# A change to a kernel

A Trainium2 kernel in raw Bass. Each change is traced through the code before it is run; then its result is given, and at the end why.

## The inputs

From the reference program:

~~~python
kernel_name = 'mk_gnn_preln_d4_gnn_r32_783b6a'
~~~

The reference program's inputs, by name, type and shape:

~~~text
x: float32 [3125, 160]
src: int32 [100000]
dst: int32 [100000]
edge_attr_10: float32 [100000, 10]
edge_attr_3: float32 [100000, 3]
edge_attr_4: float32 [100000, 4]
edge_attr_64: float32 [100000, 64]
edge_attr_8: float32 [100000, 8]
node_vec1: float32 [3125, 1]
L0_gnn_W_skip0: float32 [64, 96]
L0_gnn_W_skip1: float32 [32, 32]
L0_gnn_W_nl0: float32 [64, 64]
L0_gnn_W_nl1: float32 [32, 32]
L0_gnn_W_fc1: float32 [64, 64]
L0_gnn_W_fc2: float32 [64, 224]
L0_gnn_W_out_s: float32 [96, 96]
L0_gnn_W_out_v: float32 [128, 32]
L1_gnn_W_si0: float32 [64, 64]
L1_gnn_W_si1: float32 [32, 32]
L1_gnn_W_l1_0: float32 [64, 64]
L1_gnn_W_l1_1: float32 [32, 32]
L1_gnn_W_l2_00: float32 [64, 64]
L1_gnn_W_l2_10: float32 [32, 64]
L1_gnn_W_l2_01: float32 [64, 32]
L1_gnn_W_l2_11: float32 [32, 32]
L1_gnn_W_fc1: float32 [10, 100]
L1_gnn_W_fc2: float32 [100, 192]
L2_gnn_W1: float32 [64, 64]
L2_gnn_W2: float32 [32, 64]
L2_gnn_W3: float32 [64, 32]
L2_gnn_W4: float32 [32, 32]
L2_gnn_W5: float32 [32, 32]
L2_gnn_Ws: float32 [64, 64]
L2_gnn_Wv: float32 [32, 32]
L3_gnn_W_sc_s: float32 [64, 64]
L3_gnn_W_sc_v: float32 [32, 32]
L3_gnn_W1_s: float32 [64, 64]
L3_gnn_W1_v: float32 [32, 32]
L3_gnn_W2_s: float32 [96, 64]
L3_gnn_W2_v: float32 [96, 32]
L3_gnn_W3: float32 [96, 1]
L3_gnn_fcW1: float32 [8, 64]
L3_gnn_fcW2: float32 [64, 192]
~~~

## The kernel

This version passes the check below. Parts that the changes do not touch are left out, as marked.

~~~python
import math
from contextlib import ExitStack
import concourse.bass as bass
from concourse import mybir
F32 = mybir.dt.float32
I32 = mybir.dt.int32
I16 = mybir.dt.int16
BF16 = mybir.dt.bfloat16
ALU = mybir.AluOpType
ACT = mybir.ActivationFunctionType
AX_X = mybir.AxisListType.X
DVE, POOL, SP, ACTIVATION = mybir.EngineType.DVE, mybir.EngineType.Pool, mybir.EngineType.SP, mybir.EngineType.Activation
TENSOR = mybir.EngineType.PE
P = 128
NODES, EDGES = 3125, 100000
S0, V1 = 64, 32
NF = S0 + 3 * V1
BLOCKS = -(-NODES // P)
NPAD = BLOCKS * P
BIN = 32
BINS = NPAD // BIN
PAD_NODE = -(-NODES // BIN) * BIN
COLS = -(-EDGES // P)
GT = 8
FULL_BINS = PAD_NODE // BIN
MAX_TILES = (EDGES + FULL_BINS * (P - 1)) // P + 1
HALF = GT // 2
GROUPS = -(-MAX_TILES // GT)
TILES = GROUPS * GT
SLOTS = TILES * P
CHUNK = 23
# ... lines 32 to 38 left out
PRODS = 4
# ... lines 40 to 46 left out
R2, R3 = math.sqrt(2.0), math.sqrt(3.0)
# ... lines 48 to 57 left out
BANK = 512
WORK = 2 * PRODS * 320 + 2 * 1024
assert WORK >= 2 * PRODS * 416 + 2 * 512
PREP_FROM = SEGMENTS[2]
# ... lines 62 to 66 left out
RECORD = 4
LAG_FL = LAG_SC + 1
RECORDS = (GROUPS + 1) * PAIRS
# ... lines 70 to 78 stand in the diff
    return not is_static(v) or 0 <= v < n
class Signal:
    def __init__(self, sem, base):
        self.sem, self.base = sem, base
def wait(eng, signal, value):
    if is_static(value) and value <= 0:
        return
    if isinstance(signal, Signal):
        eng.wait_ge(signal.sem, value + signal.base)
    else:
        eng.wait_ge(signal, value)
# ... lines 90 to 106 left out
class Layer:
    def __init__(self, n):
# ... lines 109 to 111 left out
        self.width = 256 if n == 0 else 160
        self.wcols = 224 if n == 0 else 192
        self.chunks = [(0, 128), (128, 256)] if n == 0 else [(0, 64), (64, 160)] if n == 2 else [(0, 96), (64, 160)]
        self.out = {0: 192, 1: 160, 2: 160, 3: 161}[n]
        self.tab_side = 96 if n == 0 else 64
        self.lag_sc = LAG_SC if self.mlp else 0
        self.lag_fl = LAG_FL
# ... lines 119 to 170 stand in the diff
        sizes = NORM_BATCHES.get(n, ())
        self.batches = [(sum(sizes[:i]), sum(sizes[:i + 1])) for i in range(len(sizes))]
        self.root = {b + 1: i for i, (a, b) in enumerate(self.batches)}
# ... lines 174 to 180 left out
        self.count = (max(self.normed) + 3 if n in (0, 2) else max(self.normed) + 1) if n < 3 else BLOCKS + 2
    def blocks(self, step, lag):
        return self.normed.get(step - lag, [])
def gnn_program(nc, t):
    ctx = ExitStack()
    with ctx:
        def sb(name, shape, dt=F32):
            return ctx.enter_context(nc.sbuf_tensor(name, shape, dt))
        def sem(name):
            return ctx.enter_context(nc.semaphore(name))
# ... lines 191 to 203 left out
        acc = sb("acc", [P, BINS * 256])
        ident = sb("ident", [P, P])
# ... lines 206 to 210 left out
        wsum = {0: sb("wsum_0", [P, 2, 4, LAYERS[0].out])}
        tail = BINS * 256
        for n in (1, 2, 3):
            tail -= 8 * LAYERS[n].out
# ... lines 215 to 221 stand in the diff
        guide_at = onehot_at + 2 * GT * BIN
        assert guide_at % (2 * GT) == 0
        guide = acc[0:1, guide_at:guide_at + RECORDS * RECORD].bitcast(I32)
        index_at = guide_at + RECORDS * RECORD
        index_cols = -(-COLS // RING_COLS) * RING_COLS
        index = acc[:, index_at:index_at + index_cols].bitcast(I32)
# ... lines 228 to 231 left out
        w2s, w2v = sb("w2s", [96, S0]), sb("w2v", [96, 96])
# ... lines 233 to 239 left out
        def hid_t(n, q):
            each = 1024 if n == 1 else 512
            at = 2 * PRODS * LAYERS[n].row + each * q
            return work[:, at:at + each]
        table = work[:, 0:BLOCKS * NF]
        sumT = [gath[q][:, :, :].rearrange("p t c -> p (t c)")[:, 0:1024].rearrange("p (c m) -> p c m", c=2) for q in range(2)]
# ... lines 246 to 252 left out
        psum = ctx.enter_context(nc.psum_tensor("bank", [P, 8 * BANK], F32))
        pb = [psum[:, BANK * i:BANK * i + BANK] for i in range(8)]
        def bank(i, p, a, b):
            return pb[i][0:p, a:b]
# ... lines 257 to 321 left out
        s_lf = sem("s_lf")
# ... lines 323 to 364 left out
        s_e = [signals("rows0 rows1" + (" zero" if n else " ef0 ef1") + (" tr tc m1 hid w prod" if n != 2 else ""), n) for n in range(4)]
        s_c = [signals({0: "t1 sig t2"}.get(n, ""), n) for n in range(4)]
        in_lane = [16 * len(range(j, COLS, LANES)) for j in range(LANES)]
        by_column = [s_e[n] for n in COMPACT]
        for names, where, each in (("bn mean h side", s_p[1:], BLOCKS), ("ht hts m tab", (s_p[1], s_p[3]), BLOCKS),
                                   ("oh", s_e, GROUPS), ("sel", s_e, 2 * GROUPS), ("key", s_e[1:], GROUPS), ("td", s_p[1:], 16 * STORES),
# ... lines 371 to 377 stand in the diff
                    where[i][k] = Signal(shared, each * i)
        steps = [NodeSteps(n) for n in range(4)]
# ... lines 380 to 385 left out
        s_fold = sem("s_fold")
        s_apart = {e: sem(f"s_apart_{e}") for e in ("pool", "pe", "dve", "sp")}
        s_fin = sem("s_fin")
        NODE_LOADS = 4
        WRITTEN = 5
        s_last = sem("s_last")
        s_trig = sem("s_trig")
        s_rotated = sem("s_rotated")
        s_out = sem("s_out")
        loads = []
        for half in range(2):
            loads.append((w1[0][64 * half:64 * half + 64, 64 * half:64 * half + 64], t["L0_gnn_W_fc1"]))
            loads.append((w2[0][64 * half:64 * half + 64, half, :], t["L0_gnn_W_fc2"]))
            loads.append((w2[3][64 * half:64 * half + 64, half, :], t["L3_gnn_fcW2"]))
        for i in range(4):
            loads.append((w1[1][32 * i + B_10:32 * i + B_10 + 10, i, :], t["L1_gnn_W_fc1"]))
# ... lines 402 to 408 left out
        for n, (ts, tv, ks, kv) in {0: ("L0_gnn_W_nl0", "L0_gnn_W_nl1", "L0_gnn_W_skip0", "L0_gnn_W_skip1"),
# ... lines 410 to 413 left out
            for i in range(3):
                loads.append((wpv[n][32 * i:32 * i + 32, 32 * i:32 * i + 32], t[tv]))
                loads.append((wpv[n][32 * i:32 * i + 32, 96 + 32 * i:128 + 32 * i], t[kv]))
        loads.append((w2s[0:S0, :], t["L2_gnn_Ws"]))
        for i in range(3):
            loads.append((w2v[32 * i:32 * i + 32, 32 * i:32 * i + 32], t["L2_gnn_Wv"]))
# ... lines 420 to 429 stand in the diff
        def rows_b(q):
            return rows[q][:, :, :].rearrange("p t c -> p (t c)")[:, 0:GT * B_W]
        def scratch(i):
            return small[:, i, :]
# ... lines 434 to 452 left out
        def _(sp):
# ... lines 454 to 502 left out
            def edge_rows(n):
# ... lines 504 to 511 left out
                def features(g, q):
# ... lines 513 to 525 left out
                if n:
                    sp.wait_ge(s_placed, 1)
                    wait(sp, s_e[n - 1]["sel"], 2 * GROUPS)
                    if not LAYERS[n - 1].compact:
                        wait(sp, s_e[n - 1]["arrived_tiles"], 2 * GROUPS)
                    if LAYERS[n - 1].mlp:
                        wait(sp, s_e[n - 1]["tr"], GROUPS)
# ... lines 533 to 599 left out
        def _(pool):
# ... lines 601 to 735 left out
            for n in range(4):
                L, S = LAYERS[n], s_e[n]
                if n:
                    clear = -(-BINS * L.width // STORES)
                    def cleared(i, n=n, L=L, S=S, clear=clear):
                        a, b = clear * i, min(clear * (i + 1), BINS * L.width)
                        wait(pool, s_c[n - 1]["trn"], -(-b // (4 * LAYERS[n - 1].width)))
# ... lines 743 to 750 left out
                    elif n == 2:
                        for j in range(BLOCKS):
# ... lines 753 to 755 left out
                            pool.tensor_tensor(xj(j), xj(j), table[:, j * NF:(j + 1) * NF], ALU.add).then_inc(s_p[2]["side"].sem, 1)
# ... lines 757 to 760 left out
                if n == 1:
                    wait(pool, s_c[0]["trn"], BLOCKS)
                    pool.memset(acc[:, tail:], 0.0).then_inc(s_lz, 1)
# ... lines 764 to 768 left out
                if n:
                    wait(pool, s_e[n - 1]["sc"], TILES)
                def landed_tile(k, S=S):
                    if k >= 0:
                        wait(pool, S[f"gt{k % LANES}"], 16 * (k // LANES + 1))
                        if k % HALF == HALF - 1:
                            pool.sem_inc(S["arrived_tiles"].sem, 1)
                def gather_tile(k, n=n, S=S):
# ... lines 777 to 779 left out
                    if k % HALF == 0:
                        wait(pool, S["prod"], (k + HALF - 2 * GT) // 2)
                    landed_tile(k - IN_FLIGHT)
                    first, w = GT * 64 + A_IDX - A_SH, A_W - A_SH
                    at = rows[q][:, :, :].rearrange("p t c -> p (t c)")[:, u * w + first:u * w + first + 1].bitcast(I32)
                    pool.indirect_dma_start(gath[q][:, u, :], None, table_dram[n][:, :],
                                            bass.IndirectOffsetOnAxis(ap=at, axis=0)).then_inc(S[f"gt{k % LANES}"].sem, 16)
                def landed_column(k, S=S):
                    if k >= 0:
                        wait(pool, S[f"gc{k % LANES}"], 16 * (k // LANES + 1))
                        if k % HALF == HALF - 1 or k == COLS - 1:
                            pool.sem_inc(S["arrived"].sem, k % HALF + 1)
                def gather_columns(r, n=n, S=S):
# ... lines 793 to 796 left out
                    for u in range(min(RING_COLS, COLS - RING_COLS * r)):
                        k = RING_COLS * r + u
                        if u % HALF == 0 and r:
                            wait(pool, S["sc"] if n == 2 else S["prod"], free[u // HALF] & TILE_MASK)
                            pool.sem_inc(s_apart["pool"], 1)
                        landed_column(k - IN_FLIGHT)
                        pool.indirect_dma_start(gath_all[:, u, :], None, table_dram[n][:, :],
                                                bass.IndirectOffsetOnAxis(ap=index[:, k:k + 1], axis=0)).then_inc(S[f"gc{k % LANES}"].sem, 16)
# ... lines 805 to 809 left out
                else:
                    pool.wait_ge(s_nodes_of, 16 * NODE_LOADS)
                    for r in range(-(-COLS // RING_COLS)):
                        gather_columns(r)
                    for k in range(COLS - IN_FLIGHT, COLS):
                        landed_column(k)
            wait(pool, s_p[3]["side"], BLOCKS)
            for i in range(STORES - 1):
                pool.wait_ge(s_trig, 2 * i + 2)
                a, b = ENDS[i], ENDS[i + 1]
                conv = acc[:, a * 4 * NF:b * 4 * NF].rearrange("p (j c) -> p j c", j=b - a)[:, :, 1:NF + 1]
                sc = side[:, a * 192:b * 192].rearrange("p (j c) -> p j c", j=b - a)[:, :, 0:NF]
                xs = x[:, a * NF:b * NF].rearrange("p (j c) -> p j c", j=b - a)
                cosine, sine = (small[:, k, a:b].unsqueeze(2).to_broadcast([P, b - a, NF]) for k in (4, 5))
                pool.tensor_tensor(sc, sc, sine, ALU.mult).then_inc(s_rotated, 1)
                pool.tensor_tensor(conv, conv, cosine, ALU.mult).then_inc(s_rotated, 1)
                pool.wait_ge(s_rotated, 3 * i + 1)
                pool.tensor_tensor(xs, xs, sc, ALU.add).then_inc(s_rotated, 1)
                pool.wait_ge(s_rotated, 3 * i + 3)
                pool.tensor_tensor(xs, xs, conv, ALU.add).then_inc(s_fin, 1)
        @block.scalar
        def _(act):
# ... lines 832 to 840 left out
            def complete(c, half, q):
                wait(act, s_stage[1][q], half * 16 + 16)
                st = stage[1][q].rearrange("p (u c) -> p u c", c=B_W)
                at = bass.ds(c * CHUNK, CHUNK)
                act.activation(st[:, :, B_IDX:B_IDX + 1].bitcast(I32), key_i[0][:, at].unsqueeze(2),
                               ACT.Copy).then_inc(s_fill[1], 1)
                act.activation(st[:, :, B_KEY:B_KEY + 1], key_i[1][:, at].unsqueeze(2), ACT.Copy).then_inc(s_fill[1], 1)
            def prep_first():
                S = s_p[0]
                wait(act, S["var"], 1)
                act.activation(scratch(4), scratch(4), ACT.Sqrt).then_inc(S["root"].sem, 1)
                wait(act, S["rstd"], 1)
                def body(j, half, q):
# ... lines 854 to 857 left out
                    if within(j - 2, BLOCKS):
                        wait(act, S["m"], j - 1)
                        wait(act, S[f"td{q}"], half * 16 - 16)
                        act.activation(trow[q][:, :], bank(6 + q, P, 0, NF), ACT.Copy).then_inc(S["tab"].sem, 1)
# ... lines 862 to 865 left out
            def fill(c, half, q):
                wait(act, s_stage[0][q], half * 16 + 16)
                st = stage[0][q].rearrange("p (u c) -> p u c", c=A_W)
                at = bass.ds(c * CHUNK, CHUNK)
                act.activation(st[:, :, A_SH:A_SH + 3],
                               sh[:, bass.ds(c * (3 * CHUNK), 3 * CHUNK)].rearrange("p (u c) -> p u c", c=3),
                               ACT.Copy).then_inc(s_fill[0], 1)
                act.activation(st[:, :, A_IDX:A_IDX + 1].bitcast(I32), key_i[1][:, at].unsqueeze(2),
                               ACT.Copy).then_inc(s_fill[0], 1)
                act.activation(st[:, :, A_KEY:A_KEY + 1], key_f[:, at].unsqueeze(2), ACT.Copy).then_inc(s_fill[0], 1)
                act.activation(pos_r[q], pos_i[0][:, at], ACT.Copy).then_inc(s_fill[0], 1)
# ... lines 877 to 896 left out
            def fill_and_prep(c, half, q):
                fill(c, half, q)
                step, at = (c - PREP_FROM) * 2, (c - PREP_FROM)
# ... lines 900 to 909 left out
            for n in range(4):
# ... lines 911 to 915 left out
                def turned(g, S=S, tcols=tcols):
                    wait(act, S["tr"], g + 1)
                    act.activation(attrT[:, 0:tcols], bank(0, P, 0, tcols), ACT.Copy).then_inc(S["tc"].sem, 1)
                def hidden(g, q, n=n, S=S, hrows=hrows):
# ... lines 920 to 922 left out
                    else:
                        parts = 4 if n == 1 else 2
# ... lines 925 to 929 left out
                def select(g, h, q, n=n, L=L, S=S):
                    if h == 0:
                        wait(act, S["oh"], g + 1)
                        wait(act, S["sc"], g * GT - GT)
# ... lines 934 to 942 left out
                def body(g, half, q, L=L, turned=turned, hidden=hidden, select=select):
# ... lines 944 to 946 left out
                    if L.mlp and within(g + 1, GROUPS):
                        turned(g + 1)
                    select(g, 1, q)
                if L.mlp:
# ... lines 951 to 976 stand in the diff
                    act.activation(small[:, RSTD, a:b], moments[:, a:b, 1], ACT.Sqrt, bias=small[:, 9, 0:1]).then_inc(T["root"].sem, 1)
                def normed(j, n=n, T=T):
                    wait(act, T["rstd"], 1 + next(i for i, (a, b) in enumerate(steps[n].batches) if a <= j < b))
# ... lines 980 to 988 left out
                def turn_h(j, T=T):
                    wait(act, T["ht"], j + 1)
                    wait(act, T["m"], j - 1)
                    act.activation(hT[j % 2][0:96, :], bank(6, 96, 0, 256), ACT.Copy).then_inc(T["hts"].sem, 1)
                def tabled(j, T=T):
                    wait(act, T["m"], j + 1)
                    act.activation(table[:, j * NF:(j + 1) * NF], bank(7, P, 0, NF), ACT.Copy,
                                   scale=attr[:, j:j + 1]).then_inc(T["tab"].sem, 1)
                def sines(i):
                    act.wait_ge(s_trig, 2 * i + 1)
                    part = slice(ENDS[i], ENDS[i + 1])
# ... lines 1000 to 1007 stand in the diff
                        root(steps[n].root[s])
                    if n in (0, 2):
# ... lines 1010 to 1018 left out
        def _(dve):
# ... lines 1020 to 1025 left out
            def statistics():
# ... lines 1027 to 1036 left out
                dve.scalar_tensor_tensor(out=scratch(4), in0=scratch(3), scalar=0.25, in1=scratch(4),
                                         op0=ALU.mult, op1=ALU.add).then_inc(S["var"].sem, 1)
# ... lines 1039 to 1060 left out
            def vectors(i, step):
# ... lines 1062 to 1066 left out
                elif step == 1:
                    dve.tensor_reduce(norm[:, a:b], squares.rearrange("p (e c) -> p e c", c=3), AX_X, ALU.add).then_inc(s_sq, 1)
# ... lines 1069 to 1077 left out
            def count(o):
# ... lines 1079 to 1084 left out
            def bases(o):
# ... lines 1086 to 1113 left out
                for lo, hi in zip(cuts, cuts[1:]):
                    at = lo // BANK
                    dve.scalar_tensor_tensor(out=base[o][0:BINS, lo:hi], in0=prefix[0:BINS, lo:hi], scalar=first_slot[0:BINS, 0:1],
                                             in1=bank(at, BINS, lo - at * BANK, hi - at * BANK),
                                             op0=ALU.add, op1=ALU.subtract).then_inc(s_base[o], 1)
            def tiles(o):
# ... lines 1120 to 1125 left out
                if o == 0:
                    dve.tensor_scalar(tab[:, :, 0], tile_bin, -1.0, None, ALU.add).then_inc(s_tiletab, 1)
# ... lines 1128 to 1170 left out
            def rank(o, lo, hi):
                first = marked[0]
                for b in range(BINS + AHEAD):
                    if b < BINS:
                        mark(o, b, lo, hi)
                    if b >= AHEAD:
# ... lines 1177 to 1180 left out
                        dve.copy_predicated(pos_f[:, lo:hi], mask, bank(4 + r % PREFIXES, P, 0, hi - lo)).then_inc(s_pick, 1)
# ... lines 1182 to 1211 left out
            dve.tensor_reduce(falls, norm, AX_X, ALU.add).then_inc(s_falls, 1)
# ... lines 1213 to 1230 left out
            for n in range(4):
# ... lines 1232 to 1245 left out
                if n == 2:
                    dve.wait_ge(s_lw, 16 * len(late))
# ... lines 1248 to 1272 stand in the diff
                        r = rows_a(q)[1]
                        key, e0, e1 = r[:, :, A_KEY - A_SH], None, r[:, :, 0:3]
# ... lines 1275 to 1287 left out
                    wait(dve, S["sc"], g * GT - GT)
                    dve.tensor_tensor(hot, nodes, key.unsqueeze(2).to_broadcast([P, GT, BIN]),
                                      ALU.is_equal).then_inc(S["oh"].sem, 1)
                def flush(i, u, bins, n=n, L=L, S=S):
                    b = (u - L.lag_fl) % 2
                    wait(dve, S["sc"], i * 2 - (2 * L.lag_fl - 2))
                    for h in range(2):
                        wait(dve, S["fl"], i * 2 - (2 * L.lag_fl - h))
                        sums = acc[:, bass.ds(bins[h] * L.width, L.width)]
                        dve.tensor_tensor(sums, sums, bank(6 + b, P, 256 * h, 256 * h + L.width),
                                          ALU.add).then_inc(S["fl"].sem, 1)
                def products(i, g, u, half, q, record, n=n, L=L, S=S):
                    nv = (L.wcols - 128) // V1
                    if L.compact:
                        wait(dve, S["w"], i + 1)
                        wait(dve, S["arrived"], (record[3] & COLUMN_MASK) + 1)
                        for h in range(2):
                            at_bank, first = weight_place(n, u, h)
                            wt = pb[at_bank][:, first:first + L.wcols]
                            one, at = ring_column(record[2 + h]), (2 * u + h) * L.row
# ... lines 1308 to 1317 left out
                    if 2 * u % HALF == 0:
                        wait(dve, S["arrived_tiles"], g * 2 + (2 * u // HALF + 1))
# ... lines 1320 to 1322 left out
                    two = gath[q][:, 2 * u:2 * u + 2, :]
                    at = u * (2 * L.row)
# ... lines 1325 to 1334 left out
                def edges(g, half, q, n=n, L=L, o=o, select=select, flush=flush, products=products):
# ... lines 1336 to 1339 left out
                    for u in range(PAIRS):
# ... lines 1341 to 1345 left out
                        if L.mlp and within(i, TILES // 2):
# ... lines 1347 to 1349 left out
                        if is_static(g) and g == GROUPS and u == L.lag_fl - 1:
                            break
# ... lines 1352 to 1377 stand in the diff
                    if n == 1:
                        dve.scalar_tensor_tensor(out=xj(j), in0=po[:, 0:NF], scalar=small[:, 6, j:j + 1],
                                                 in1=xj(j), op0=ALU.mult, op1=ALU.add).then_inc(C["ev"].sem, 1)
                    elif n == 2:
                        dve.scalar_tensor_tensor(out=xj(j), in0=po[:, 0:NF], scalar=0.0, in1=xj(j),
                                                 op0=ALU.max, op1=ALU.add).then_inc(C["ev"].sem, 1)
                    elif n == 3:
                        dve.tensor_scalar(acc[:, j * (4 * NF):j * (4 * NF) + NF + 1], po[:, 0:NF + 1],
                                          attr[:, j:j + 1], 1 / math.sqrt(960.0), ALU.mult, ALU.mult).then_inc(C["ev"].sem, 1)
                    else:
                        dve.scalar_tensor_tensor(out=tmp[q][:, :], in0=po[:, 0:192], scalar=1 / 32.0, in1=sj(j),
                                                 op0=ALU.mult, op1=ALU.add).then_inc(C["t1"].sem, 1)
                def gated(j, C=C):
# ... lines 1391 to 1398 left out
                    dve.tensor_tensor(xj(j), xj(j), trow[q][:, :], ALU.add).then_inc(C["ev"].sem, 1)
                def normal(j, C=C, T=T):
                    wait(dve, C["ev"], j + 1)
# ... lines 1402 to 1404 left out
                def guess(i, T=T):
# ... lines 1406 to 1410 left out
                    dve.tensor_scalar(y, y, -1.0, float(0x5f3759df), ALU.mult, ALU.add).then_inc(T["guess"].sem, 1)
# ... lines 1412 to 1417 left out
                def aside(j, n=n, T=T):
                    wait(dve, T["tab"], j + 1)
                    if n == 0:
                        dve.scalar_tensor_tensor(out=xj(j), in0=bank(7, P, NF, 2 * NF), scalar=attr[:, j:j + 1], in1=xj(j),
                                                 op0=ALU.mult, op1=ALU.add).then_inc(T["side"].sem, 1)
# ... lines 1423 to 1425 left out
                def angles(i):
                    a, b = ENDS[i], ENDS[i + 1]
                    big = 12582912.0
                    conv = acc[:, a * 4 * NF:b * 4 * NF].rearrange("p (j c) -> p j c", j=b - a)
                    angle, turns = small[:, 2, a:b], small[:, 3, a:b]
                    wait(dve, s_c[3]["ev"], b)
# ... lines 1432 to 1441 left out
                    dve.tensor_scalar(turns, turns, -1.0, math.pi / 2, ALU.mult, ALU.add).then_inc(s_trig, 1)
                def turned_out(i):
                    a, b = ENDS[i], ENDS[i + 1]
                    conv = acc[:, a * 4 * NF:b * 4 * NF].rearrange("p (j c) -> p j c", j=b - a)
                    sc = side[:, a * 192:b * 192].rearrange("p (j c) -> p j c", j=b - a)[:, :, 0:NF]
                    xs = x[:, a * NF:b * NF].rearrange("p (j c) -> p j c", j=b - a)
                    cosine, sine = small[:, 4, a:b], small[:, 5, a:b]
                    dve.wait_ge(s_trig, 2 * i + 2)
                    shape = [P, b - a, NF]
                    link(dve.tensor_tensor(sc, sc, sine.unsqueeze(2).to_broadcast(shape), ALU.mult))
                    link(dve.tensor_tensor(xs, xs, sc, ALU.add))
# ... lines 1453 to 1458 stand in the diff
                    wait(dve, s_p[2]["side"], BLOCKS)
                if n == 1:
                    link(dve.tensor_scalar(small[:, 6, :], attr[:, :], 0.125 / math.sqrt(96.0), None, ALU.mult))
                for s in range(steps[n].count):
                    if s < BLOCKS:
                        turn_sums(s)
# ... lines 1465 to 1483 left out
        def _(pe):
            pe.wait_ge(s_const, 1)
            def prep_first():
                S = s_p[0]
                ns = LAYERS[0].tab_side
                def body(j, half, q):
                    if within(j, BLOCKS):
# ... lines 1491 to 1493 left out
                        pe.transpose(bank(4 + q, 96, 0, 128), hbuf[q][:, 64:NF], ident[:, :]).then_inc(S["ht"].sem, 1)
                    if within(j - 1, BLOCKS):
# ... lines 1496 to 1501 left out
                        ws, wv = wps[0][0:64, :], wpv[0]
# ... lines 1503 to 1505 left out
                        pe.matmul(bank(r, P, ns, 96 + ns), hv, wv[:, 96:192], start=False, stop=True,
                                  skip_group_check=True).then_inc(S["m"].sem, 1)
                pipeline(pe, BLOCKS, 3, 2, 1, body)
            used, ranked = [0], [0]
            def count(o):
# ... lines 1511 to 1529 left out
            def rows_of_tiles(o):
                pe.wait_ge(s_tiletab, o + 1)
                count = 4 if o else 1
                for c in range(TCOLS):
                    at = P * (c % 4)
                    ins = pe.matmul(bank(c // 4, count, at, at + P), tab[:, c, 0:count], ident[:, :], start=True, stop=True,
                                    skip_group_check=True)
# ... lines 1537 to 1540 left out
            def turn_keys():
                pe.wait_ge(s_flat, 1)
                for c in range(TCOLS):
                    rows = min(P, COLS - c * P)
                    at = P * (c % 4)
                    ins = pe.transpose(bank(c // 4, P, at, at + rows), flat_index[0:rows, P * c:P * c + P], ident[0:rows, 0:rows])
                ins.then_inc(s_turned, 1)
            def rank(o, lo, hi):
                for b in range(BINS):
# ... lines 1550 to 1552 left out
                    pe.matmul(out, tri_h, marks[used[0] % MARKS][:, 0:hi - lo], start=True, stop=False).then_inc(s_used, 1)
# ... lines 1554 to 1581 left out
            for n in range(4):
                L, S, C = LAYERS[n], s_e[n], s_c[n]
                if n:
                    wait(pe, s_c[n - 1]["ev"], BLOCKS)
                if n != 2:
                    wait(pe, s_p[n]["side"], BLOCKS)
                    wait(pe, s_p[n]["tab"], BLOCKS)
# ... lines 1589 to 1610 stand in the diff
                    if n == 0:
                        for p in range(4):
                            i = pe.transpose(bank(0, P, 128 * p, 128 * p + 128), rows_a(q)[0][:, 128 * p:128 * p + 128], ident[:, :])
                    else:
                        for p in range(2):
                            i = pe.transpose(bank(0, P, 128 * p, 128 * p + 128), rows_b(q)[:, 128 * p:128 * p + 128], ident[:, :])
# ... lines 1617 to 1650 left out
                def sums(i, g, u, half, q, n=n, L=L, S=S):
# ... lines 1652 to 1662 left out
                    wait(pe, S["fl"], i * 2 - (2 * L.lag_sc + 2 * RING - 2))
                    for h in range(2):
# ... lines 1665 to 1669 left out
                        else:
                            a = t * L.row
                            pe.matmul(out, sel[qv][:, t, 96:224], work[:, a + NF:a + NF + L.width], start=True, stop=False,
                                      skip_group_check=True)
                            ins = pe.matmul(bank(6 + b, P, 256 * h, 256 * h + NF), sel[qv][:, t, 0:128],
                                            work[:, a:a + NF], start=False, stop=True, skip_group_check=True)
                        ins.then_inc(S["sc"].sem, 1)
# ... lines 1677 to 1694 left out
                    hidden(0)
                written_out(GROUPS, 1 if L.mlp else 0, edges)
                wait(pe, S["fl"], TILES)
# ... lines 1698 to 1721 stand in the diff
                    wait(pe, T["hts"], j)
                    pe.transpose(bank(6, 96, 0, 128), hbuf[j % 2][:, 0:96], ident[:, :])
                    pe.transpose(bank(6, 96, 128, 256), hbuf[j % 2][:, 64:NF], ident[:, :]).then_inc(T["ht"].sem, 1)
                def prepare(j, n=n, T=T):
# ... lines 1726 to 1728 left out
                    both = bank(7, P, 0, 2 * NF).rearrange("p (w c) -> p w c", w=2)
                    pe.matmul(both[:, :, 0:S0], hT[j % 2][0:96, 0:128], wps[n + 1][:, :].rearrange("p (w c) -> p w c", w=2),
                              start=True, stop=True, skip_group_check=True)
# ... lines 1732 to 1739 stand in the diff
                        for j in steps[n].blocks(s, 2):
                            prepare(j)
                        for j in steps[n].blocks(s, 1):
                            turn_h(j)
_WEIGHTS = ["L0_gnn_W_skip0", "L0_gnn_W_skip1", "L0_gnn_W_nl0", "L0_gnn_W_nl1", "L0_gnn_W_fc1", "L0_gnn_W_fc2",
            "L0_gnn_W_out_s", "L0_gnn_W_out_v", "L1_gnn_W_si0", "L1_gnn_W_si1", "L1_gnn_W_l1_0", "L1_gnn_W_l1_1",
# ... lines 1746 to 1751 left out
def kernel(**inputs):
# ... lines 1753 to 1763 left out
    order = _feature_order(np)
# ... lines 1765 to 1784 left out
~~~

## The check

Each version is built for the chip and then run in the instruction-level simulator with its race detector on. The run must end, and the outputs must be finite and agree with the reference within bounds. A version can fail by a data race, a semaphore race, a deadlock, NaN or inf, wrong values, a read of memory that it has not written, or a refusal by the build. The simulator fills memory that was never written with NaN and refuses most reads of bytes that still belong to an earlier tile.

## Change 1, to the kernel above

~~~diff
--- before.py
+++ after.py
@@ -70,9 +70,9 @@
 TILE_MASK, COLUMN_MASK = 1023, 1023
 assert TILES <= TILE_MASK and COLS <= COLUMN_MASK
 HALVES = -(-COLS // HALF)
-IN_FLIGHT = 3
+IN_FLIGHT = 4
 LANES = 4
-assert IN_FLIGHT < LANES and GT % LANES == 0 and HALF % LANES == 0
+assert IN_FLIGHT <= LANES and GT % LANES == 0 and HALF % LANES == 0
 def is_static(v):
     return isinstance(v, int)
 def within(v, n):
@@ -119,52 +119,61 @@
         self.compact = n in COMPACT
         self.row = 416 if n == 0 else 320
 LAYERS = [Layer(n) for n in range(4)]
+def slot(features):
+    return features // 4, features % 4
 def sum_weights(n):
     put = []
+    def add(name, a, features, kind, col, factor=1.0):
+        put.append((name, a, a + V1, *slot(features), V1 * kind, col, factor))
     if n == 0:
-        put.append(("L0_gnn_W_out_s", 0, 64, 0, 0, 0, 0, 1.0))
+        for h in range(2):
+            add("L0_gnn_W_out_s", V1 * h, h, 0, 0)
         for i in range(3):
-            put.append(("L0_gnn_W_out_v", 64, 96, 0 if i < 2 else 1, 0, (64, 96, 0)[i], 96 + 32 * i, 1.0))
-            put.append(("L0_gnn_W_out_s", 64, 96, 0, 1 + i, 32 * i, 0, 1.0))
-            put.append(("L0_gnn_W_out_v", 0, 64, 1, 1 + i, 64, 96 + 32 * i, 1.0))
+            add("L0_gnn_W_out_v", 64, 2 + i, 0, 96 + 32 * i)
+            add("L0_gnn_W_out_s", 64, i, 1 + i, 0)
+            for h in range(2):
+                add("L0_gnn_W_out_v", V1 * h, 6 + h, 1 + i, 96 + 32 * i)
             for j in range(3):
                 if j != i:
-                    sign = 1.0 if i == (j + 1) % 3 else -1.0
-                    put.append(("L0_gnn_W_out_v", 96, 128, 0 if j == 0 else 1, 1 + i, (96, 0, 32)[j],
-                                96 + 32 * (3 - i - j), sign))
+                    add("L0_gnn_W_out_v", 96, 3 + j, 1 + i, 96 + 32 * (3 - i - j), 1.0 if i == (j + 1) % 3 else -1.0)
         return put
     if n == 2:
-        put.append(("L2_gnn_W1", 0, 64, 0, 0, 0, 0, 1.0))
+        for h in range(2):
+            add("L2_gnn_W1", V1 * h, h, 0, 0)
         for i in range(3):
-            put.append(("L2_gnn_W4", 0, 32, 1, 0, 32 * i, 64 + 32 * i, 1.0))
-            put.append(("L2_gnn_W3", 0, 64, 0, 1 + i, 0, 64 + 32 * i, 1.0))
-            put.append(("L2_gnn_W2", 0, 32, 1, 1 + i, 32 * i, 0, 1.0 / R3))
+            add("L2_gnn_W4", 0, 2 + i, 0, 64 + 32 * i)
+            add("L2_gnn_W2", 0, 2 + i, 1 + i, 0, 1.0 / R3)
+            for h in range(2):
+                add("L2_gnn_W3", V1 * h, h, 1 + i, 64 + 32 * i)
             for j in range(3):
                 if j != i:
-                    sign = 1.0 if i == (j + 1) % 3 else -1.0
-                    put.append(("L2_gnn_W5", 0, 32, 1, 1 + i, 32 * j, 64 + 32 * (3 - i - j), sign / R2))
+                    add("L2_gnn_W5", 0, 2 + j, 1 + i, 64 + 32 * (3 - i - j), (1.0 if i == (j + 1) % 3 else -1.0) / R2)
         return put
     if n == 1:
         ws, wv, o = (("L1_gnn_W_l2_00", 0), ("L1_gnn_W_l2_10", 0)), (("L1_gnn_W_l2_01", 0), ("L1_gnn_W_l2_11", 0)), 0
     else:
         ws, wv, o = (("L3_gnn_W2_s", 0), ("L3_gnn_W2_s", 64)), (("L3_gnn_W2_v", 0), ("L3_gnn_W2_v", 64)), 1
-        put.append(("L3_gnn_W3", 0, 64, 0, 0, 0, 0, 1.0))
-    put.append((ws[0][0], 0, 64, 0, 0, 0, o, 1.0))
-    for i, (k, r) in enumerate(((1, 0), (1, 64), (0, 64))):
-        put.append((wv[0][0], 0, 64, 0, k, r, o + 64 + 32 * i, 1.0))
-        put.append((wv[1][0], wv[1][1], wv[1][1] + 32, 1, 0, 32 * i, o + 64 + 32 * i, 1.0))
-        put.append((ws[1][0], ws[1][1], ws[1][1] + 32, 1, 1, 32 * i, o, 1.0))
+    for h in range(2):
+        add(ws[0][0], V1 * h, h, 0, o)
         if n == 3:
-            put.append(("L3_gnn_W3", 64, 96, 1, 1, 32 * i, 0, 1.0))
+            add("L3_gnn_W3", V1 * h, h, 0, 0)
+    for i in range(3):
+        for h in range(2):
+            add(wv[0][0], V1 * h, h, 1 + i, o + 64 + 32 * i)
+        add(wv[1][0], wv[1][1], 2 + i, 0, o + 64 + 32 * i)
+        add(ws[1][0], ws[1][1], 2 + i, 1 + i, o)
+        if n == 3:
+            add("L3_gnn_W3", 64, 2 + i, 1 + i, 0)
     return put
 def sum_products(n):
     if n == 0:
-        return [(0, 0, 128, 0, 160), (1, 0, 128, 160, 192), (0, 1, 128, 0, 96), (0, 2, 128, 0, 192), (0, 3, 128, 0, 160),
-                (1, 1, 128, 96, 192), (1, 2, 128, 96, 160), (1, 3, 128, 96, 192)]
-    if n == 2:
-        return [(0, 0, 128, 0, 96), (0, 1, 128, 96, 160)] + [(i // 4, i % 4, 128, 0, 160) for i in (2, 3, 4)]
-    o = 1 if n == 3 else 0
-    return [(0, 0, 128, 0, o + 160), (0, 1, 128, o + 64, o + 128), (1, 0, 96, o + 64, o + 160), (1, 1, 96, 0, o + 64)]
+        spans = [(0, 96), (0, 96), (0, 128), (128, 192), (96, 192), (96, 160), (96, 192), (96, 192)]
+    elif n == 2:
+        spans = [(0, NF)] * 5
+    else:
+        o = 1 if n == 3 else 0
+        spans = [(0, o + NF)] * 2 + [(0, o + 96 + V1 * i) for i in range(3)]
+    return [(*slot(i), lo, hi) for i, (lo, hi) in enumerate(spans)]
 NORM_BATCHES = {0: (3,) * 7 + (2, 1, 1), 1: (1,) * BLOCKS, 2: (1,) * BLOCKS}
 class NodeSteps:
     def __init__(self, n):
@@ -215,7 +224,7 @@
             wsum[n] = acc[:, tail:tail + 8 * LAYERS[n].out].rearrange("p (c k o) -> p c k o", c=2, k=4)
         first_node = acc[:, BINS * LAYERS[1].width:BINS * LAYERS[1].width + TCOLS * P]
         fold_at = BINS * LAYERS[1].width + TCOLS * P
-        turned_w = acc[:, fold_at:fold_at + 8 * 192].rearrange("p (i c r) -> p i c r", i=8, c=2)
+        turned_w = acc[:, fold_at:fold_at + 5 * 2 * P].rearrange("p (i c r) -> p i c r", i=5, c=2)
         onehot_at = fold_at + 8 * 192
         assert tail >= onehot_at + 2 * GT * BIN
         onehot = [acc[:, onehot_at + GT * BIN * q:onehot_at + GT * BIN * (q + 1)].rearrange("p (t b) -> p t b", t=GT) for q in range(2)]
@@ -371,7 +380,7 @@
                                    ("gt0 gt1 gt2 gt3", s_e[0:1], 0), ("arrived_tiles", s_e[0:1], 0),
                                    ("gc0", by_column, in_lane[0]), ("gc1", by_column, in_lane[1]), ("gc2", by_column, in_lane[2]),
                                    ("gc3", by_column, in_lane[3]), ("arrived", by_column, COLS),
-                                   ("sc fl", s_e, TILES), ("trn ca cd big ev", s_c, BLOCKS)):
+                                   ("sc fl", s_e, TILES), ("trn big ev", s_c, BLOCKS)):
             for k in names.split():
                 shared = sem(f"s_{k}")
                 for i in range(len(where)):
@@ -420,10 +429,6 @@
         def sum_factors(n):
             return [(wsum[n][r:r + b - a, c, k, col:col + t[name].shape[1]], f)
                     for name, a, b, c, k, r, col, f in sum_weights(n) if f != 1.0]
-        def by_bin(a):
-            return a.rearrange("p (b k m) -> p k b m", b=4, k=4)
-        def by_kind(a):
-            return a.rearrange("p (k b m) -> p k b m", b=4, k=4)
         def rows_a(q):
             flat = rows[q][:, :, :].rearrange("p t c -> p (t c)")
             return flat[:, 0:GT * 64], flat[:, GT * 64:GT * A_W].rearrange("p (t c) -> p t c", t=GT)
@@ -951,26 +956,6 @@
                     turned(0)
                 written_out(GROUPS, 0, body)
                 T = s_p[n + 1] if n < 3 else None
-                def turn_sums(j, n=n, L=L, C=C):
-                    q, at = j % 2, 2 * (j % 2)
-                    wait(act, C["trn"], j + 1)
-                    wait(act, C["big"], j - 1)
-                    if n % 2:
-                        turned = by_bin(bank(at, S0, 0, 512))
-                        act.activation(by_kind(sumT[q][0:S0, 0, :])[:, 0:2], turned[:, 0:2], ACT.Copy)
-                        for k in range(2):
-                            i = act.activation(by_kind(sumT[q][S0:P, 0, :])[:, k], turned[:, 3 - k], ACT.Copy)
-                        i.then_inc(C["ca"].sem, 1)
-                    elif n == 2:
-                        turned, packed = by_bin(bank(at, S0, 0, 512)), sumT[q].rearrange("p c m -> p (c m)")[:, 0:256]
-                        for h in range(2):
-                            i = act.activation(packed[S0 * h:S0 * h + S0, :].rearrange("p (k b m) -> p k b m", k=2, b=4),
-                                               turned[:, h:4:2], ACT.Copy)
-                        i.then_inc(C["ca"].sem, 1)
-                    else:
-                        a, b = L.chunks[0]
-                        act.activation(by_kind(sumT[q][0:b - a, 0, :]), by_bin(bank(at, b - a, 0, 512)),
-                                       ACT.Copy).then_inc(C["ca"].sem, 1)
                 def root(i, n=n, T=T):
                     a, b = steps[n].batches[i]
                     wait(act, T["mean"], b)
@@ -1000,8 +985,6 @@
                     act.activation(scratch(4)[:, part], scratch(2)[:, part], ACT.Sin)
                     act.activation(scratch(5)[:, part], scratch(3)[:, part], ACT.Sin).then_inc(s_trig, 1)
                 for s in range(steps[n].count):
-                    if s < BLOCKS:
-                        turn_sums(s)
                     if n == 3 and s in ENDS[1:]:
                         sines(ENDS.index(s) - 1)
                     if n and s in steps[n].root:
@@ -1248,25 +1231,17 @@
                     for m, f in sum_factors(2):
                         ins = dve.tensor_scalar(m, m, f, None, ALU.mult)
                     ins.then_inc(s_lf, 1)
-                    for i in range(4):
+                    pack = wsum[2].rearrange("p c k o -> p (c k) o")
+                    for i in range(3):
+                        count = min(2, 5 - 2 * i)
                         dve.wait_ge(s_fold, i + 1)
-                        ins = dve.tensor_copy(turned_w[0:96, 2 * i:2 * i + 2, :, :],
-                                              bank(i, 96, 0, 384).rearrange("p (i c r) -> p i c r", i=2, c=2))
-                        ins.then_inc(s_lf, 1)
-                    pack = wsum[2].rearrange("p c k o -> p (c k) o")
-                    for i in range(4):
-                        dve.wait_ge(s_fold, i + 5)
-                        two = bank(i, 96, 0, 320).rearrange("p (i o) -> p i o", i=2)
-                        if i < 2:
-                            for h in range(2):
-                                ins = dve.tensor_copy(pack[S0 * h:S0 * h + S0, i, :], two[0:S0, h, :])
-                        elif i == 2:
-                            dve.tensor_copy(pack[0:96, 2, :], two[:, 1, :])
-                            for k in range(3):
-                                ins = dve.tensor_copy(pack[96:P, 2 + k, :], two[V1 * k:V1 * k + V1, 0, :])
-                        else:
-                            ins = dve.tensor_copy(pack[0:96, 3:5, :], two)
-                        ins.then_inc(s_lf, 1)
+                        dve.tensor_copy(turned_w[0:96, 2 * i:2 * i + count, :, :],
+                                        bank(i, 96, 0, 256 * count).rearrange("p (i c r) -> p i c r", i=count, c=2)).then_inc(s_lf, 1)
+                    for i in range(3):
+                        count = min(2, 5 - 2 * i)
+                        dve.wait_ge(s_fold, i + 4)
+                        dve.tensor_copy(pack[:, 2 * i:2 * i + count, :],
+                                        bank(i, P, 0, NF * count).rearrange("p (i o) -> p i o", i=count)).then_inc(s_lf, 1)
                 def select(g, half, q, n=n, L=L, S=S):
                     wait(dve, S[f"rows{q}"], (half + 1) * 16)
                     if L.rowsA:
@@ -1352,26 +1327,12 @@
                 select(0, 0, 0)
                 written_out(GROUPS, 1, edges)
                 T = s_p[n + 1] if n < 3 else None
-                def turn_sums(j, n=n, L=L, C=C):
-                    q, at = j % 2, 2 * (j % 2) + 1
-                    wait(dve, C["trn"], j + 1)
+                def turn_sums(j, L=L, C=C):
+                    parts = L.width // V1
                     wait(dve, C["big"], j - 1)
-                    if n % 2:
-                        dve.tensor_copy(by_kind(sumT[q][0:96, 1, :])[:, 0], by_bin(bank(at, 96, 0, 512))[:, 0])
-                        for i in range(3):
-                            part = slice(V1 * i, V1 * i + V1)
-                            ins = dve.tensor_copy(by_kind(sumT[q][part, 1, :])[:, 1], by_bin(pb[at][part, 0:512])[:, 1 + i])
-                        ins.then_inc(C["cd"].sem, 1)
-                    elif n == 2:
-                        packed = sumT[q].rearrange("p c m -> p (c m)")[:, 256:640]
-                        dve.tensor_copy(packed[0:96, :].rearrange("p (k b m) -> p k b m", k=3, b=4), by_bin(bank(at, 96, 0, 512))[:, 1:4])
-                        for i in range(3):
-                            ins = dve.tensor_copy(packed[96:P, P * i:P * i + P].rearrange("p (b m) -> p b m", b=4),
-                                                  by_bin(pb[at][V1 * i:V1 * i + V1, 0:512])[:, 0])
-                        ins.then_inc(C["cd"].sem, 1)
-                    else:
-                        a, b = L.chunks[1]
-                        dve.tensor_copy(by_kind(sumT[q][0:b - a, 1, :]), by_bin(bank(at, b - a, 0, 512))).then_inc(C["cd"].sem, 1)
+                    dve.transpose(sumT[j % 2].rearrange("p c m -> p (c m)")[:, 0:parts * P],
+                                  acc[:, 4 * j * L.width:4 * (j + 1) * L.width].rearrange("p (i k f) -> p k i f", i=4, f=V1)
+                                  ).then_inc(C["trn"].sem, 1)
                 def update(j, n=n, C=C):
                     po, q = pb[4 + j % 2], j % 2
                     wait(dve, C["big"], j + 1)
@@ -1453,6 +1414,7 @@
                     link(dve.tensor_tensor(conv[:, :, 1:NF + 1], conv[:, :, 1:NF + 1],
                                            cosine.unsqueeze(2).to_broadcast(shape), ALU.mult))
                     dve.tensor_tensor(xs, xs, conv[:, :, 1:NF + 1], ALU.add).then_inc(s_last, 1)
+                wait(dve, S["fl"], TILES)
                 if n == 0:
                     link(dve.memset(small[:, 9, :], EPS))
                 if n == 2:
@@ -1589,22 +1551,22 @@
                 else:
                     pe.wait_ge(s_nodes_of, 16 * NODE_LOADS)
                     pe.wait_ge(s_lf, 1)
-                    for i in range(8):
-                        w = wsum[2][0:96, i // 4, i % 4, :]
+                    for i in range(5):
+                        w = wsum[2][:, i // 4, i % 4, :]
                         for c in range(2):
-                            a = (i % 2) * 192 + 96 * c
-                            ins = pe.transpose(bank(i // 2, 96, a, a + 96), w[:, 64 * c:64 * c + 96], ident[0:96, 0:96])
-                        if i % 2:
+                            a = (i % 2) * 256 + 128 * c
+                            ins = pe.transpose(bank(i // 2, 96, a, a + P), w[:, 64 * c:64 * c + 96], ident[:, :])
+                        if i % 2 or i == 4:
                             ins.then_inc(s_fold, 1)
-                    for i in range(8):
+                    for i in range(5):
                         if i % 2 == 0:
                             pe.wait_ge(s_lf, 2 + i // 2)
                         a = (i % 2) * NF
-                        pe.matmul(bank(i // 2, 96, a, a + S0), turned_w[0:96, i, 0, :], w2s[:, :], start=i % 2 == 0, stop=True,
+                        pe.matmul(bank(i // 2, P, a, a + S0), turned_w[0:96, i, 0, :], w2s[:, :], start=i % 2 == 0, stop=True,
                                   skip_group_check=True)
-                        ins = pe.matmul(bank(i // 2, 96, a + S0, a + NF), turned_w[0:96, i, 1, :], w2v[:, :], start=False, stop=True,
+                        ins = pe.matmul(bank(i // 2, P, a + S0, a + NF), turned_w[0:96, i, 1, :], w2v[:, :], start=False, stop=True,
                                         skip_group_check=True)
-                        if i % 2:
+                        if i % 2 or i == 4:
                             ins.then_inc(s_fold, 1)
                 def turn(g, half, q, n=n, S=S):
                     wait(pe, S[f"ef{q}" if n == 0 else f"rows{q}"], (half + 1) * 16)
@@ -1698,24 +1660,15 @@
                 if n:
                     pe.wait_ge(s_lw, 16 * len(late))
                 if n == 2:
-                    pe.wait_ge(s_lf, 9)
+                    pe.wait_ge(s_lf, 7)
                 order = sum_products(n)
                 T = s_p[n + 1] if n < 3 else None
-                def turn_sums(j, L=L, C=C):
-                    wait(pe, C["ca"], j - 1)
-                    wait(pe, C["cd"], j - 1)
-                    for c, (a, b) in enumerate(L.chunks):
-                        for i in range(4):
-                            at = (4 * j + i) * L.width
-                            ins = pe.transpose(bank(2 * (j % 2) + c, b - a, 128 * i, 128 * i + 128), acc[:, at + a:at + b], ident[:, :])
-                    ins.then_inc(C["trn"].sem, 1)
                 def products(j, n=n, C=C, order=order):
-                    wait(pe, C["ca"], j + 1)
-                    wait(pe, C["cd"], j + 1)
+                    wait(pe, C["trn"], j + 1)
                     wait(pe, C["t1"] if n == 0 else C["ev"], j - 1)
-                    for i, (c, k, rr, lo, hi) in enumerate(order):
-                        ins = pe.matmul(bank(4 + j % 2, P, lo, hi), sumT[j % 2][0:rr, c, 128 * k:128 * k + 128],
-                                        wsum[n][0:rr, c, k, lo:hi], start=(i == 0), stop=(i == len(order) - 1), skip_group_check=True)
+                    for i, (c, k, lo, hi) in enumerate(order):
+                        ins = pe.matmul(bank(4 + j % 2, P, lo, hi), sumT[j % 2][:, c, 128 * k:128 * k + 128],
+                                        wsum[n][:, c, k, lo:hi], start=(i == 0), stop=(i == len(order) - 1), skip_group_check=True)
                     ins.then_inc(C["big"].sem, 1)
                 def turn_h(j, T=T):
                     wait(pe, T["h"], j + 1)
@@ -1732,8 +1685,6 @@
                     pe.matmul(both[:, :, S0:NF], hT[j % 2][0:96, 128:256], wpv[n + 1][:, :].rearrange("p (w c) -> p w c", w=2),
                               start=False, stop=True, skip_group_check=True).then_inc(T["m"].sem, 1)
                 for s in range(steps[n].count):
-                    if s < BLOCKS:
-                        turn_sums(s)
                     if 0 <= s - 1 < BLOCKS:
                         products(s - 1)
                     if n in (0, 2):
~~~

### Trace

1. Hunks in order.
- `IN_FLIGHT` goes 3 to 4 with `LANES` 4, and the assert is relaxed. Touches `gt0..3` and `gc0..3`.
- `slot`, `sum_weights` and `sum_products` place weights as 32-row pieces at row `V1 * kind` of slot (features//4, features%4).
- `turned_w` becomes 5x2x128 columns.
- The `ca` and `cd` semaphores go; `by_bin` and `by_kind` go.
- ScalarE's `turn_sums` and its call go.
- VectorE's layer 2 fold takes 3 + 3 copies.
- VectorE's `turn_sums` becomes one `dve.transpose` from `acc` to `sumT`, incrementing `trn`.
- VectorE gains `wait(dve, S["fl"], TILES)`.
- TensorE's fold takes five slots, `s_lf` 9 becomes 7, its `turn_sums` goes, and `products` waits on `trn`.

2. Can two gathers share a lane? Gather k first calls `landed_tile(k - 4)`, which waits lane k%4 for 16*((k-4)//4+1). At k=4 that is lane 0 at 16, before lane 0's second gather. At k=17 it is lane 1 at 64, which counts k=1, 5, 9, 13. One DMA per semaphore is outstanding at a time. The Trainium skill's DMA page asks for one semaphore per in-flight slot, and this keeps it.

3. Could the later landing starve VectorE and deadlock? `arrived_tiles` rises when k%4 is 3. Before the `prod` wait of k=16 the last landed tile is 11, so the count is 3. The wait is prod >= (16+4-16)//2 = 2, pairs 0 and 1, needing a count of 1. With three in flight tile 12 had landed too, but 12%4 is 0 and raised nothing. For columns, `arrived` at a multiple-of-four k likewise stands at k-4 in both versions. The column drain `range(COLS - IN_FLIGHT, COLS)` follows the constant. The tile drain and `RING_COLS` are in lines left out.

4. What does the transpose put where? The Vector page says 32x32 blocks are transposed independently, so data stays in its partition quadrant. A row of `acc` is kind*32 + node, as `by_bin` had "(b k m)" on the transposed side. The input is viewed as group k, bin i, feature f. The output at partition 32*kind+f, column 128*k+32*i+node is the sum of feature 32k+f. Layer 0 has 256/32 = 8 parts, 1024 columns, exactly `sumT`'s width; the others have 5, 640 columns. `products` reads column 128*k of chunk c, 512*c+128*k, which is `slot`.

5. Do the weights follow? Layer 0: old `W_out_v` for kind 0 sat in features 64, 96, 128, now groups 2+i. Old `W_out_s` 64:96 sat at chunk 0 row 32*i, now group i, kind 1+i. The 64-row piece at chunk 1 row 64 is features 192:256, now groups 6 and 7. The cross terms at features 96, 128, 160 are groups 3+j. Signs and columns are unchanged.
Layers 1 and 3: old packing gave (1,0), (1,64), (0,64) = kinds 1, 2, 3, since `turned[:, 3 - k]` put kind 3 in slot 0 and kind 2 in slot 1. The new kind is 1+i. Chunk 1 began at feature 64, so 32*i there is group 2+i. Layer 3's `W3` pieces match. Layer 2: `W1` and `W3` use groups 0 and 1; `W4`, `W2` and `W5` use 2+i or 2+j, with the same factors.

6. Do the spans cover every nonzero weight? Layer 0: group 2 holds 96:128 and 0:96, span 0:128. Group 3 holds 128:160 and 160:192, span 128:192. Group 4 holds 160:192 and 96:128, span 96:192. Group 5 holds 128:160 and 96:128, span 96:160. Groups 6 and 7 use 96:192. Layers 1 and 3: group 2+i ends at o+64+32i+32, matching `o + 96 + V1 * i`.

7. Do narrower first spans break PSUM accumulation? The first matmul writes 0:96 with start. The PSUM page says this clears bits over the whole bank in the written quadrants, here all four. Group 2 overwrites 96:128, group 3 overwrites 128:192, and later matmuls add. All 192 columns of `po` are written.

8. Are the rows now read from `wsum` written? Slots of `wsum[1..3]` lie in `acc[:, tail:]`, which Pool zeroes on all partitions. `wsum_0`'s clearing is in a line left out; the old products already read all 128 rows with weights in only part of them.

9. Layer 2 fold counts. Transposes of i=0..4 write bank i//2, at most column 512, giving `s_fold` 1, 2, 3. VectorE's factor step sets `s_lf` 1, then three copies make 2, 3, 4. Matmuls i=0, 2, 4 wait 2, 3, 4, so each bank is rewritten only after its copy. `s_fold` becomes 4, 5, 6; VectorE waits i+4 and raises `s_lf` to 5, 6, 7; TensorE waits 7. The last trip has count 1: 256 columns, then 160. K is 96 and M is 128. `pack` is overwritten after every transpose of `wsum[2]` has completed, since matmuls complete in order. The first matmul of each i has start only on the even i, and the bits of the bank's other columns were cleared then. `turned_w` ends at 1280 of the 1536 columns before `onehot_at`.

10. Is `acc` final before VectorE reads it? The flush writes `acc` on the same engine, and the Vector page warns that its drain does not make a same-engine read safe. The new wait on `fl` at TILES sits after `written_out` and before the step loop. Every increment comes from an already issued flush, so it also cannot hang.

11. Does `sumT`, an alias of `gath`, still have readers or DMAs? The flush waited on `sc`, which follows the matmuls, and VectorE itself waits on `arrived_tiles` or `arrived`, except in layer 2, where TensorE waits on `arrived` before the matmuls. Slot reuse: block j waits big >= j-1, that is products(j-2). At j=0 and 1 nothing is waited for and the slots are fresh; at j=24 products(22) is done. The write is ordered.

12. Does the loop hang? TensorE's products(j) needs trn j+1 and ev (or t1) j-1. VectorE at step s waits for products(s-2), which needs updates through block s-4, issued in earlier steps on any usual lag; the exact update lag is left out. No circular wait shows.

13. Removed waits: `ca` and `cd` were read only by TensorE's deleted lines as printed. `trn` still means that `acc` has been read, which is what Pool's `cleared` and the `memset` of the tail need. Banks 0 to 3 now have no user in this phase, so no collision arises. ScalarE's remaining steps carry their own waits on `mean`, `rstd`, `m`, `ht` and `s_trig`.

14. Is the transpose operand legal? Both sides are SBUF fp32, the input with a partition dimension and three free dimensions of step 32, width and 1; 32-multiples on both axes. The output has two dimensions and the input four, with equal element counts. The Trainium skill does not say whether the builder wants equal shapes, so a refusal remains possible.

15. Weighing: no certain fault is found. The riskiest new access is the transpose reading `acc` right after VectorE's own flushes, and `wait(dve, S["fl"], TILES)` closes it. The residual doubt is a builder refusal over the transpose's shapes, then a left-out line. The forecast is a pass.

Verdict before the run: it passes the check (chance of passing: 79 in 100).

### Result

The version failed with a semaphore race.

~~~text
SemaphoreRace: DVE (I-124806) increments semaphore 245:s_trig from 2 to 3 and is not ordered after Pool (I-22301)'s wait for it >= 2, which can be met by Activation (I-38875) (incremented it to 2) and also by this update: on hardware the wait may pass after either.
~~~

## Trying a fix

The message sets DVE's increment of `s_trig` from 2 to 3 against Pool's wait for at least 2. Increment 3 is the last line of `angles(1)`; Activation's increment to 2 ends `sines(0)`; Pool waits `2 * i + 2` at i = 0. Before the change, Activation's `turn_sums` in and after the step of `sines(0)` raised `ca`, TensorE's `products` waited on it, and VectorE waited on `big`. That chain likely ordered `angles(1)` behind `sines(0)`. Deleting Activation's `turn_sums` and the `ca` waits cut it, so increment 3 follows neither Pool's wait nor the increments it counted. A repair must order each later `angles` after the preceding `sines`. Waiting for `2 * i` inside `angles` covers every store and keeps the new transpose.

~~~diff
--- before.py
+++ after.py
@@ -1390,4 +1390,5 @@
                     conv = acc[:, a * 4 * NF:b * 4 * NF].rearrange("p (j c) -> p j c", j=b - a)
                     angle, turns = small[:, 2, a:b], small[:, 3, a:b]
+                    wait(dve, s_trig, 2 * i)
                     wait(dve, s_c[3]["ev"], b)
                     link(dve.tensor_scalar(angle, conv[:, :, 0], 0.1, None, ALU.mult))
~~~

At i = 0 the helper skips the wait. At i = 1 it needs 2, made of increments by `angles(0)` and `sines(0)`, so increment 3 follows everything Pool's first wait counted; later stores repeat this. `sines(i - 1)` needs only the earlier `angles(i - 1)`, so no circular wait shows. The remaining risk is another order that `ca` or `cd` carried in left-out lines, or a wrong value hidden by the early stop. Chance of passing: 85 in 100.

The patched version passed the check.

The pass confirms that waiting for `2 * i` in `angles` removes the race; the patched version was not run on a chip. It cures the fault and keeps the transpose, but VectorE can no longer start a later `angles` before the preceding `sines` ends. The try's "in and after the step of `sines(0)`" is too wide: that step's `turn_sums(s)` stands before `sines`, so only later ones carried the order. The values of `ENDS` are in lines left out, so it is inferred that `angles(1)` waits for a block turned in a later step than `sines(0)`. The try's "A repair must order each later `angles` after the preceding `sines`" is too strict: an order after Pool's wait, or a semaphore of its own for each of the two engines' increments, would also do.

## Why change 1 failed

By the rule for counted waits, an increment that a wait did not count but that can also meet it must be ordered after that wait or after the increments it counted. Before the change, a `turn_sums` of ScalarE in a later step than `sines(0)` gave the second order, through `ca`, `big` and `ev`. On hardware Pool could otherwise multiply by `small` rows 4 and 5 before ScalarE writes them. How likely that timing is was not measured.

The trace in hindsight. Step 13 went wrong in what it drew from "`ca` and `cd` were read only by TensorE's deleted lines", which is true of the printed lines. It checked the deleted waits only for `acc` and the PSUM banks, and closed ScalarE because its steps "carry their own waits", `s_trig` among them. That looks at ScalarE as a waiter. No step asked what ScalarE's `ca` increments ordered for others, and Pool's use of `s_trig` was never visited.

The printed code showed the question to ask: `.then_inc(s_trig, 1)` stands in both `angles` and `sines`, and Pool counts the two together. Asking what holds `angles(1)` behind `sines(0)` finds nothing printed after the deletion.

Step 12 looked only for circular waits, not for VectorE running ahead of ScalarE. Step 14's doubt about a refusal was not what the check met, and the pass of the patched version settles it: the builder takes the transpose's shapes. Step 15 carried step 13's gap into its forecast of a pass.

To carry over. When a change removes an engine's step from a cross-engine chain, list every semaphore that more than one engine increments and whose increments the chain may have ordered, whether or not this engine is one of them. Then check that each increment that a wait does not count still comes after that wait or after the increments it counted.
